# A change to a kernel

A Trainium2 kernel in raw Bass. Each change is traced through the code before it is run; then its result is given, and at the end why.

## The inputs

From the reference program:

~~~python
kernel_name = 'mk_conv_preact_d1_conv_nhwc1024_a5e183'
_drawn_inputs = setup_inputs
def setup_inputs(seed: int = 0):
    np.random.seed(seed)
    _w = jnp.asarray
    def _rec_inputs():
        import jax
        import jax.numpy as jnp
        _gk = jax.random.key(seed)
        x = -0.0002928 + 1 * jax.random.normal(jax.random.fold_in(_gk, 1), (2, 16, 128, 1024), jnp.float32)
        return x
    x = _rec_inputs()
    def _L0_conv_setup():
        import jax, jax.numpy as jnp
        import numpy as np
        EMBED_DIM = 1024
        NUM_HEADS = 16
        LB_HEADS = 8
        LA_HEADS = 8
        HEAD_DIM = EMBED_DIM // NUM_HEADS
        def _masked_attention(xf, Wq, Wk, Wv, lookahead):
            q = jnp.einsum('bnd,hed->bhne', xf, Wq)
            k = jnp.einsum('bnd,hed->bhne', xf, Wk)
            v = jnp.einsum('bnd,hed->bhne', xf, Wv)
            scale = 1.0 / jnp.sqrt(jnp.asarray(q.shape[-1], q.dtype))
            s = jnp.einsum('bhqe,bhke->bhqk', q, k) * scale
            n = s.shape[-1]
            i = jnp.arange(n)
            mask = i[:, None] <= i[None, :] if lookahead else i[:, None] >= i[None, :]
            s = jnp.where(mask, s, jnp.finfo(s.dtype).min)
            p = jax.nn.softmax(s, axis=-1)
            return jnp.einsum('bhqk,bhke->bhqe', p, v)
        key = jax.random.key(seed)
        ks = jax.random.split(key, 8)
        B, T, F, D = (2, 16, 128, EMBED_DIM)
        def xavier(k, shape):
            fan_out, fan_in = (shape[-2], shape[-1])
            lim = float(np.sqrt(6.0 / (fan_in + fan_out)))
            return jax.random.uniform(k, shape, jnp.float32, -lim, lim)
        return {'x': jax.random.normal(ks[0], (B, T, F, D), jnp.float32), 'Wq_lb': xavier(ks[1], (LB_HEADS, HEAD_DIM, D)), 'Wk_lb': xavier(ks[2], (LB_HEADS, HEAD_DIM, D)), 'Wv_lb': xavier(ks[3], (LB_HEADS, HEAD_DIM, D)), 'Wq_la': xavier(ks[4], (LA_HEADS, HEAD_DIM, D)), 'Wk_la': xavier(ks[5], (LA_HEADS, HEAD_DIM, D)), 'Wv_la': xavier(ks[6], (LA_HEADS, HEAD_DIM, D)), 'Wo': xavier(ks[7], (D, D))}
    _L0_conv_all = _L0_conv_setup()
    _L0_conv_in = {k: v for k, v in _L0_conv_all.items() if k in ('Wq_lb', 'Wk_lb', 'Wv_lb', 'Wq_la', 'Wk_la', 'Wv_la', 'Wo', )}
    del _L0_conv_all
    return {
        "x": x,
        "L0_conv_Wq_lb": _L0_conv_in["Wq_lb"],
        "L0_conv_Wk_lb": _L0_conv_in["Wk_lb"],
        "L0_conv_Wv_lb": _L0_conv_in["Wv_lb"],
        "L0_conv_Wq_la": _L0_conv_in["Wq_la"],
        "L0_conv_Wk_la": _L0_conv_in["Wk_la"],
        "L0_conv_Wv_la": _L0_conv_in["Wv_la"],
        "L0_conv_Wo": _L0_conv_in["Wo"],
    }
def setup_inputs(seed=0):
    import zlib
    import numpy as np
    out = dict(_drawn_inputs(seed))
    spreads = {}
    factors = {}
    for name, (base, spread) in spreads.items():
        noise = np.random.default_rng([zlib.crc32(name.encode()), seed]).standard_normal(out[name].shape)
        drawn = base * np.exp(spread * noise) if base else spread * noise
        out[name] = jnp.asarray(drawn.astype(out[name].dtype))
    for name, factor in factors.items():
        out[name] = (out[name] * factor).astype(out[name].dtype)
    return out
~~~

## The kernel

This version passes the check below. Parts that the changes do not touch are left out, as marked.

~~~python
# ... lines 1 to 3 stand in the diff
F32 = mybir.dt.float32
F32R = mybir.dt.float32r
BF16 = mybir.dt.bfloat16
ALU = mybir.AluOpType
ACT = mybir.ActivationFunctionType
AX = mybir.AxisListType
P = 128
B = 2
T = 2048
D = 1024
E = 64
HEADS = 8
KINDS = 2
LB, LA = 0, 1
G_HEADS = KINDS * B * HEADS
NC = D // P
NQ = 512
GROUP = 32
GN_EPS = 1e-5
SCALE = float(E) ** -0.5
MASKED = -1.0e30
# ... lines 25 to 28 left out
BLOCKS = 16
PAIR_BLOCKS = 8
V_RAWS = 4
TOK = T // P
V_TILES = PAIR_BLOCKS * (T // NQ)
TILES_KIND = V_TILES + TOK
HALF = T // 2
X_UNITS = 2 * NC
# ... lines 37 to 43 stand in the diff
        def sem(name):
            return ctx.enter_context(nc.semaphore(name))
        xh = sb("xh", [P, NC, T], F32R)
        xl = sb("xl", [P, NC, T], F32R)
        xs = sb("xs", [P, X_SLOTS, HALF])
        w_raw = sb("w_raw", [P, D])
        wh = sb("wh", [P, 2, NC, P], F32R)
        wl = sb("wl", [P, 2, NC, P], F32R)
        stage_h = sb("stage_h", [P, 2, NQ], F32R)
        stage_l = sb("stage_l", [P, 2, NQ], F32R)
        average = sb("average", [P, P])
        stats = sb("stats", [P, NC, T // NQ, 6])
# ... lines 56 to 64 left out
        with nc.sbuf_tensor("x_first", [P, X_PLACES - X_SLOTS, HALF], F32) as x_first:
            pass
        vh = sb("vh", [P, NC, NQ], F32R)
        vl = sb("vl", [P, NC, NQ], F32R)
        bank = [ctx.enter_context(nc.psum_tensor(f"proj{n}", [P, NQ], F32)) for n in range(8)]
        x_loaded = [sem(f"x_loaded{n}") for n in range(X_PLACES)]
        w_loaded = sem("w_loaded")
        v_loaded = [sem(f"wv_loaded{n}") for n in range(V_RAWS)]
# ... lines 73 to 83 left out
        x_high = sem("x_high")
        x_low_pool = sem("x_low_pool")
        x_low_dve = sem("x_low_dve")
        x_counted = sem("x_counted")
        w_high = sem("w_high")
        w_low = sem("w_low")
        v_high = sem("wv_high")
        v_low = sem("wv_low")
# ... lines 92 to 99 stand in the diff
                for u in range(2):
                    body(2 * m + u, u, True)
            if final:
                for u in range(2):
                    body(2 * turns + u, u, False)
        def tile(b, kind, t):
            return (b * KINDS + kind) * TILES_KIND + t
        def raw(b, kind, n):
            return 2 + (b * KINDS + kind) * PAIR_BLOCKS + n
        def unit(b, h):
            return (h // 2, h % 2) if b == 0 else (h % NC, h // NC)
        def columns(half):
# ... lines 112 to 127 left out
        block = ctx.enter_context(nc.Block())
        @block.sync
        def _(sp):
            def load_w(src, r):
                reached(sp, w_low, r)
                sp.dma_start(w_raw[:, :], src).then_inc(w_loaded, 16)
            def load_x(b, again, h):
                if b == 0 and h >= X_PLACES:
                    wait_x_low(sp, 0, h - X_PLACES)
                elif b == 1 and h < X_SLOTS:
                    sp.wait_ge(v_low, again * V_RAWS + h + 1)
                elif b == 1 and again:
                    wait_x_low(sp, 1, h - X_SLOTS)
                elif b == 1:
                    sp.wait_ge(x_counted, X_UNITS + h - X_SLOTS + 1)
                c, half = unit(b, h)
                sp.dma_start(staged(place(b, h)), xT[b, c][:, columns(half)]).then_inc(x_loaded[place(b, h)], 16)
            def load_v(b, kind):
                for k in range(V_RAWS):
                    if (b, kind) == (0, LA):
                        sp.wait_ge(x_counted, 2 * X_UNITS - X_SLOTS + k + 1)
                    elif kind == LA:
                        sp.wait_ge(v_low, 2 * V_RAWS + k + 1)
                    else:
                        wait_x_low(sp, b, X_UNITS - X_SLOTS + k)
                    sp.dma_start(xs[:, k, :], wv[kind, k]).then_inc(v_loaded[k], 16)
            def store(high, low, t, n):
                slot = t % 2
                for dst, stage, done, stored in ((high, stage_h, out_high, stored_h), (low, stage_l, out_low, stored_l)):
                    sp.wait_ge(done, n + 1)
                    sp.dma_start(dst, stage[:, slot, :].bitcast(F32)).then_inc(stored[slot], 16)
            def load_later(b, kind, n):
                later = (n + (kind * PAIR_BLOCKS + 2)) % BLOCKS
                load_w(wqk[bass.ds(later, 1)].rearrange("a p d -> (a p) d"), n + raw(b, kind, 0))
            def store_qk(b, kind, n, q, position):
                row = n // 4 * (B * 4) + n % 4 + (kind * 2 * B + b) * 4
                store(*(kept[bass.ds(row, 1), :, q * NQ:(q + 1) * NQ].rearrange("a p t -> (a p) t")
                        for kept in (qk_h, qk_l)), q, position)
            for h in range(X_UNITS):
                load_x(0, False, h)
                if h in (1, 3):
                    load_w(wqk[h // 2], h // 2)
            for b in range(B):
                for kind in range(KINDS):
                    def one(n, u, more, b=b, kind=kind):
                        if more:
                            load_later(b, kind, n)
                        for q in range(T // NQ):
                            store_qk(b, kind, n, q, n * 4 + tile(b, kind, q))
                    if kind == LB:
# ... lines 178 to 181 left out
                        for at, t in enumerate(FIRST_ORDER):
# ... lines 183 to 190 left out
                        one(1, 1, True)
                        if b == 0:
                            for h in range(X_SLOTS):
                                load_x(1, True, h)
                    blocks(sp, b == B - 1 and kind == KINDS - 1, one)
                    for t in range(TOK):
                        heads = slice((kind * B + b) * HEADS, (kind * B + b + 1) * HEADS)
                        if b == 0 and kind == LB:
# ... lines 199 to 210 stand in the diff
            eng.tensor_tensor(xl[:, c, columns(half)], staged(place(b, h)), xh[:, c, columns(half)].bitcast(F32),
                              ALU.subtract).then_inc(done, 1)
        @block.gpsimd
        def _(pool):
            for h in range(X_UNITS):
# ... lines 216 to 221 stand in the diff
            def product(t, c, of):
                u, q = t // 4, t % 4
                for w, x in of:
                    last = nc.tensor.matmul(bank[t][:, :], w[:, u, c, :], x[:, c, q * NQ:(q + 1) * NQ],
                                            start=(c == 0 and w is wh and x is xh), stop=(c == NC - 1 and w is wl))
                return last
            def sum_mean(k, chunks):
                pe.wait_ge(channel_ready, k + 1)
# ... lines 230 to 236 left out
            def first_blocks_of_all():
# ... lines 238 to 241 left out
                for c in range(NC):
                    for half, tiles in enumerate((FIRST_ORDER[:4], FIRST_ORDER[4:7])):
                        wait_x_low(pe, 0, 2 * c + half)
                        for k, t in enumerate(tiles):
                            last = product(t, c, products)
                            if c == NC - 1:
                                last.then_inc(tile_done, 1)
# ... lines 249 to 255 left out
                last.then_inc(tile_done, 1)
            def first_blocks_again():
                pe.wait_ge(w_low, raw(1, LB, 0))
                for at, t in enumerate(FIRST_ORDER):
                    pe.wait_ge(out_low, tile(1, LB, 0) - 8 + t + 1)
# ... lines 261 to 264 left out
                    last.then_inc(tile_done, 1)
            pe.wait_ge(average_ready, 5)
            for b in range(B):
                for kind in range(KINDS):
                    def one(n, u, more, b=b, kind=kind):
                        pe.wait_ge(w_low, n + (raw(b, kind, 0) - 1))
                        for q in range(T // NQ):
                            ahead = 5 if u == 0 and q >= 2 else 7
                            reached(pe, out_low, n * 4 + (tile(b, kind, q) - ahead))
                            cols = slice(q * NQ, (q + 1) * NQ)
                            for c in range(NC):
                                for w, x in products:
                                    last = nc.tensor.matmul(
                                        bank[4 * u + q][:, :], w[:, u, c, :], x[:, c, cols],
                                        start=(c == 0 and w is wh and x is xh),
                                        stop=(c == NC - 1 and w is wl))
                            last.then_inc(tile_done, 1)
                    if kind == LB:
# ... lines 283 to 286 left out
                    blocks(pe, b == B - 1 and kind == KINDS - 1, one)
                    pe.wait_ge(v_low, (b * KINDS + kind + 1) * V_RAWS)
                    for t in range(TOK):
                        if (b, kind) == (0, LA):
                            if t == 1:
                                pe.wait_ge(out_low, tile(b, kind, V_TILES))
# ... lines 293 to 297 left out
                        pe.wait_ge(out_low, tile(b, kind, V_TILES + t) - 7)
                        cols = slice(t * P, (t + 1) * P)
                        for c in range(NC):
                            for x, w in ((xh, vh), (xh, vl), (xl, vh)):
                                last = nc.tensor.matmul(bank[t % 8][:, :], x[:, c, cols], w[:, c, :],
                                                        start=(c == 0 and x is xh and w is vh),
                                                        stop=(c == NC - 1 and x is xl))
                        last.then_inc(tile_done, 1)
        def split_block(eng, high, u, r, freed):
            reached(eng, tile_done, freed)
# ... lines 308 to 315 left out
        def split_v(eng, high, b, kind):
            reached(eng, tile_done, tile(b, kind, 0))
            for k in range(V_RAWS):
                r = b * KINDS + kind
                cs = slice(2 * k, 2 * k + 2)
                src = xs[:, k, :].rearrange("p (c e) -> p c e", c=2)
                if high:
# ... lines 323 to 325 left out
                    eng.activation(vh[:, cs, :], src, ACT.Copy).then_inc(v_high, 1)
                else:
                    eng.wait_ge(v_high, r * V_RAWS + k + 1)
                    eng.tensor_tensor(vl[:, cs, :], src, vh[:, cs, :].bitcast(F32),
                                      ALU.subtract).then_inc(v_low, 1)
        def high_out(eng, t, n):
            slot = t % 2
            eng.wait_ge(tile_done, n + 1)
            reached(eng, stored_h[slot], n // 2 * 16)
            reached(eng, out_low, n - 1)
            eng.activation(stage_h[:, slot, :], bank[t % 8][:, :], ACT.Copy).then_inc(out_high, 1)
        def low_out(eng, t, n):
            slot = t % 2
            eng.wait_ge(out_high, n + 1)
            reached(eng, stored_l[slot], n // 2 * 16)
            eng.tensor_tensor(stage_l[:, slot, :], bank[t % 8][:, :], stage_h[:, slot, :].bitcast(F32),
                              ALU.subtract).then_inc(out_low, 1)
        def weights_and_tiles(eng, high, b, between):
            part_out = high_out if high else low_out
            for kind in range(KINDS):
                def one(n, u, more, b=b, kind=kind):
                    for q in range(T // NQ):
# ... lines 348 to 350 left out
                if kind == LB:
                    for at, t in enumerate(FIRST_ORDER):
                        between(kind, "first", at)
# ... lines 354 to 361 left out
                blocks(eng, b == B - 1 and kind == KINDS - 1, one)
                for t in range(TOK):
                    between(kind, "before", t)
                    part_out(eng, t, tile(b, kind, V_TILES + t))
                    between(kind, "behind", t)
        AGAIN = {8: (0, 1), 9: (2, 3), 11: (4, 5), 12: (6, 7)}
        @block.scalar
        def _(act):
            def high_x(b, h):
# ... lines 371 to 375 left out
                else:
                    act.wait_ge(x_normal, NC + h + 1)
                    act.wait_ge(tile_done, tile(0, LA, V_TILES + (half + 1) * TOK // 2))
                nc.scalar.activation(xh[:, c, columns(half)], staged(place(b, h)), ACT.Copy).then_inc(x_high, 1)
# ... lines 380 to 383 left out
            def between_first(kind, at, t):
                if kind == LA and at == "before" and t == 5:
                    root(NC, slice(0, NC))
                if kind == LA and at == "before" and t in AGAIN:
                    for h in AGAIN[t]:
                        high_x(1, h)
            def between_second(kind, at, t):
                if at == "first" and t < 2:
# ... lines 392 to 406 left out
        def _(dve):
            def count_x(b, h):
# ... lines 409 to 411 left out
                for q in range(2):
                    last = nc.vector.bn_stats(stats[:, c, 2 * half + q, :], staged(n)[:, q * NQ:(q + 1) * NQ])
# ... lines 414 to 445 left out
            def between_first(kind, at, t):
                if kind == LB and at == "before":
                    count_x(1, t)
                if kind == LA and at == "before":
# ... lines 450 to 456 left out
                        inverted(NC, slice(0, NC))
                    for h in AGAIN.get(t, ()):
                        normal_x(1, h)
                if kind == LA and at == "behind":
                    if t in AGAIN:
                        low_x(dve, 1, AGAIN[t][1], x_low_dve)
                    if t in (13, 14):
# ... lines 464 to 469 stand in the diff
                            normal_x(1, h)
                        if h % 2:
                            low_x(dve, 1, h, x_low_dve)
            nc.vector.memset(average[:, :], 0.0).then_inc(average_ready, 1)
            dve.wait_ge(average_ready, 1)
            for k in range(P // GROUP):
                part = slice(k * GROUP, (k + 1) * GROUP)
                nc.vector.memset(average[part, part], 1.0 / GROUP).then_inc(average_ready, 1)
# ... lines 478 to 498 left out
STAGES = T // NQ
S_TILES = 40
# ... lines 501 to 503 left out
PAIRS = G_HEADS // 2
RR = T // 16
JP = 8
# ... lines 507 to 514 left out
LOAD_TILE = (2, 5, 8, 11, 15)
# ... lines 516 to 520 left out
def score_tile(kind, t):
# ... lines 522 to 526 left out
    qb, j = (s, t) if kind == LB else (STAGES - 1 - s, TOK - 1 - t)
    if over < 0:
        return s, t, qb, j, 0, NQ, None
    if kind == LB:
        return s, t, qb, j, over * P, NQ - over * P, over * P
    return s, t, qb, j, 0, NQ - over * P, NQ - (over + 1) * P
def max_unit(kind, n):
# ... lines 534 to 538 left out
    keys = (4 * s + r + 1) * P
    lo, hi = m * NQ, min(keys, (m + 1) * NQ)
    diagonal = keys - P if hi == keys else None
    if kind == LB:
        return s, r, m, 4 * s + r, lo, hi - lo, diagonal
    return (s, r, m, TOK - 1 - 4 * s - r, T - hi, hi - lo,
            None if diagonal is None else T - keys)
def slots(has_next, has_before):
    plan = []
    for t in range(S_TILES):
# ... lines 549 to 555 left out
        for s, at in DIVIDE_SLOT.items():
# ... lines 557 to 559 left out
        for s, at in LEAVE_SLOT.items():
            if at == t and (has_before or s < 3):
                plan.append(("leave", False, s))
        for (part, half), at in ROUND_SLOT.items():
            if at == t and has_before:
                plan.append(("round " + part, False, half))
        for n, at in OP_SLOT.items():
            if at == t and has_before:
                plan.append(("project", False, n))
        for half, at in ADD_SLOT.items():
            if at == t and has_before:
                plan.append(("add", False, half))
        for w, at in WO_SLOT.items():
            if at == t and not has_before:
                plan.append(("weights", False, w))
        plan.append(("values", False, t))
    return plan
def prologue():
    return ([("max", False, n) for n in range(4)] + [("diagonal", False, 0), ("shift", False, 0)]
            + [("max", False, n) for n in range(4, 12)] + [("diagonal", False, 1),
# ... lines 580 to 631 stand in the diff
        max_ready = sem("max_ready")
        diagonal_made = sem("diagonal_made")
        row_ready = sem("row_ready")
        shift_ready = sem("shift_ready")
        scored = sem("scored")
        exp_done = sem("exp_done")
        high_act = sem("high_act")
        high_dve = sem("high_dve")
# ... lines 640 to 650 left out
        def pairs(eng, body):
            for i in range(PAIRS):
                after = i + 1 - (i + 1 == PAIRS)
                body(i, LB if i < PAIRS // 2 else LA,
                     None if i + 1 == PAIRS else LB if after < PAIRS // 2 else LA)
        def heads(eng, do):
            for step, _, n in prologue():
                do(step, LB, 0, 0, n)
# ... lines 659 to 669 left out
            for step in ("leave", "invert", "spread", "divide"):
                do(step, LA, PAIRS, 0, 3)
            for part, half in ROUND_SLOT:
                do("round " + part, None, PAIRS, 0, half)
            for half in range(2):
                for n in range(12 * half, 12 * half + 12):
                    do("project", None, PAIRS, 0, n)
                do("add", None, PAIRS, 0, half)
# ... lines 678 to 710 left out
        def low_part(eng, done, kind, i, p, n):
            part = slice(0, score_tile(kind, n % S_TILES)[5])
            wait_high(eng, i, p, n)
            reached(eng, weighed, count(i, p, S_TILES, n - 3))
            eng.tensor_tensor(p_low[:, n % 4, part], probs[:, n % 4, part],
                              p_high[:, n % 4, part].bitcast(F32), ALU.subtract).then_inc(done, 1)
        def first_head(i, p):
            return isinstance(i, int) and (i, p) == (0, 0)
        def put_diagonal(eng, i, p, n):
            eng.wait_ge(max_ready, count(i, p, STAGES, n + 1))
            reached(eng, row_ready, count(i, p, STAGES, n))
            eng.tensor_tensor(diagonal[:, :, :],
                              eye[:, :].bitcast(F32).rearrange("p (a q) -> p a q", a=1).broadcast_to([P, 4, P]),
                              minus_max[:, n % 2, :].rearrange("p (r a) -> p r a", a=1)
                              .bitcast(F32).broadcast_to([P, 4, P]), ALU.mult).then_inc(diagonal_made, 1)
        block = ctx.enter_context(nc.Block())
        @block.sync
        def _(sp):
            def load_head(i, p, kind, during=None):
                row = i + kind * PAIRS // 2
                def at(tile):
# ... lines 732 to 744 stand in the diff
                                 kept[bass.ds(2 * i + p, 1)].rearrange("a p t e -> (a p) t e")).then_inc(v_loaded[p], 16)
            def residual(g, half):
                reached(sp, stored[half], g * 16)
                sp.dma_start(res[:, half, :], x_res[bass.ds(g, 1)].rearrange("a p d -> (a p) d")
                             [:, half * NQ:(half + 1) * NQ]).then_inc(res_loaded[half], 16)
            def rows_out(g, half):
# ... lines 751 to 757 stand in the diff
                    if of is not None:
# ... lines 759 to 764 stand in the diff
                                         wo[:, w // 2, (w % 2) * NQ:(w % 2 + 1) * NQ]).then_inc(wo_loaded[w % 2], 16)
                        sp.wait_ge(wo_split, WO_UNITS)
                        for half in range(2):
                            residual(0, half)
                    if p == 1 or not isinstance(i, int) or i > 0:
                        before = 2 * i + (p - 1)
                        for half in range(2):
                            rows_out(before, half)
                            residual(before + 1, half)
            pairs(sp, pair)
            for half in range(2):
                rows_out(G_HEADS - 1, half)
            for half in range(2):
# ... lines 778 to 800 stand in the diff
                nc.gpsimd.memset(v[:, p, :, 3 * E:VC].bitcast(F32), 0.0).then_inc(cleared, 1)
            def do(step, kind, i, p, n):
                if step == "scores" and n % 4 in LOW_POOL:
                    low_part(pool, low_pool, kind, i, p, n)
            heads(pool, do)
        @block.scalar
        def _(act):
            def do(step, kind, i, p, n):
# ... lines 809 to 815 stand in the diff
                    cols = score_tile(kind, n)[5]
                    act.wait_ge(scored, count(i, p, S_TILES, n + 1))
                    wait_low(act, i, p, n - 4)
                    nc.scalar.activation(probs[:, n % 4, 0:cols], scores[n % 2][:, 0:cols], ACT.Exp,
                                         scale=SCALE).then_inc(exp_done, 1)
                    if n % 4 in HIGH_ACT:
                        reached(act, weighed, count(i, p, S_TILES, n - 3))
                        nc.scalar.activation(p_high[:, n % 4, 0:cols], scores[n % 2][:, 0:cols], ACT.Exp,
                                             scale=SCALE).then_inc(high_act, 1)
                elif step == "leave":
# ... lines 826 to 828 left out
                    nc.scalar.activation(acc_s[:, :].rearrange("p (a j r) -> p a j r", a=2, j=JP),
                                         acc[n % 2][:, :].rearrange("p (r j a) -> p a j r", j=JP, a=2),
                                         ACT.Copy).then_inc(acc_copied, 1)
                elif step == "weights":
                    act.wait_ge(wo_loaded[n % 2], 16 * (n // 2 + 1))
                    nc.scalar.activation(wo_h[:, n // 2, (n % 2) * NQ:(n % 2 + 1) * NQ], res[:, n % 2, :],
                                         ACT.Copy).then_inc(wo_high, 1)
                elif step == "round high":
                    act.wait_ge(o_ready, count(i, p, STAGES, 0))
                    reached(act, projected, count(i, p, 2, -2))
                    js = slice(n * JP // 2, (n + 1) * JP // 2)
                    nc.scalar.activation(o_high[:, js, :], o_full[:, js, :], ACT.Copy).then_inc(o_high_ready, 1)
# ... lines 841 to 850 stand in the diff
            def div_kind(kind, i, p, n):
                if n == 3 and p == 0 and isinstance(i, int) and i == PAIRS // 2:
                    return LB
                return kind
            def both_parts(kind, i, p, n):
                if n % 4 in HIGH_DVE:
                    cols = score_tile(kind, n % S_TILES)[5]
                    dve.wait_ge(exp_done, count(i, p, S_TILES, n + 1))
                    reached(dve, weighed, count(i, p, S_TILES, n - 3))
                    nc.vector.tensor_copy(p_high[:, n % 4, 0:cols],
                                          probs[:, n % 4, 0:cols]).then_inc(high_dve, 1)
                if n % 4 in LOW_DVE:
                    low_part(dve, low_dve, kind, i, p, n)
            def do(step, kind, i, p, n):
                if step == "diagonal":
                    put_diagonal(dve, i, p, n)
                elif step == "max":
                    s, r, m, _, key, cols, square = max_unit(kind, n)
                    bank_of = turn_bank("max", i, p, n)
                    dve.wait_ge(max_scored, count(i, p, M_UNITS, n + 1))
                    if square is not None:
                        own = bank_of[:, square - key:square - key + P]
                        nc.vector.tensor_tensor(own, own, (beyond if kind == LB else below)[:, :].bitcast(F32),
                                                ALU.add).then_inc(max_masked, 1)
                        dve.wait_ge(max_masked, count(i, p, 4 * STAGES, 4 * s + r + 1))
                    at = r if kind == LB else 3 - r
                    nc.vector.tensor_reduce(part_max[:, s % 2, at, m:m + 1], bank_of[:, 0:cols],
# ... lines 878 to 885 left out
                elif step == "values" and n == S_TILES - 1 - AHEAD:
                    if isinstance(i, int) and (i, p) == (PAIRS - 1, 1):
                        both_parts(kind, i, p, S_TILES - 1)
                elif step == "weights":
                    part = (slice(None), n // 2, slice((n % 2) * NQ, (n % 2 + 1) * NQ))
                    dve.wait_ge(wo_high, n + 1)
                    nc.vector.tensor_tensor(wo_l[part], res[:, n % 2, :], wo_h[part].bitcast(F32),
                                            ALU.subtract).then_inc(wo_split, 1)
                elif step == "invert":
# ... lines 895 to 897 left out
                    nc.vector.transpose(inv[:, :], acc_s[E:P, :]).then_inc(divide_step, 1)
# ... lines 899 to 901 left out
                elif step == "spread":
                    steps = divided(i, p, n)
                    dve.wait_ge(divide_step, steps + 2)
                    nc.vector.transpose(inv[:, :], inv_c[:, :].rearrange("e (b c) -> e b c", c=1)
                                        .broadcast_to([E, NQ // 32, 32])).then_inc(divide_step, 1)
                elif step == "divide":
# ... lines 908 to 910 left out
                    qb = n if div_kind(kind, i, p, n) == LB else STAGES - 1 - n
                    rows = slice(qb * NQ // 16, (qb + 1) * NQ // 16)
                    for a in range(2):
                        sums, by = (x.rearrange("e (a j r) -> e a j r", j=JP, a=2)[:, a]
                                    for x in (acc_s[0:E, :], inv[:, :]))
                        last = nc.vector.tensor_tensor(o_full[a * E:(a + 1) * E, :, rows], sums, by, ALU.mult)
                    last.then_inc(o_ready, 1)
                elif step == "round low":
                    dve.wait_ge(o_high_ready, count(i, p, 2, n - 1))
                    js = slice(n * JP // 2, (n + 1) * JP // 2)
                    nc.vector.tensor_tensor(o_low[:, js, :], o_full[:, js, :], o_high[:, js, :].bitcast(F32),
                                            ALU.subtract).then_inc(o_low_ready, 1)
                elif step == "add":
# ... lines 924 to 926 left out
                    nc.vector.tensor_tensor(res[:, half, :], rows_bank[:, :], res[:, half, :],
                                            ALU.add).then_inc(added, 1)
            heads(dve, do)
        @block.tensor
        def _(pe):
            pe.wait_ge(consts, 5)
            def do(step, kind, i, p, n):
                if step == "max":
                    _, _, _, qc, key, cols, _ = max_unit(kind, n)
                    if n == 0:
# ... lines 937 to 944 stand in the diff
                    pe.wait_ge(diagonal_made, count(i, p, STAGES, n + 1))
                    wait_turn(pe, "shift", i, p, n)
                    nc.tensor.matmul(turn_bank("shift", i, p, n)[:, :], v[:, 0, 0, E:E + 1].broadcast_to([P, P]), diagonal[:, :, :],
                                     start=True, stop=True).then_inc(row_ready, 1)
                elif step == "scores":
                    s, at, qb, j, col, cols, square = score_tile(kind, n)
                    if n == 0:
                        pe.wait_ge(second_loaded[p], 32 * (i + 1))
                    if at == 0:
                        pe.wait_ge(shift_ready, count(i, p, STAGES, s + 1))
                    if (n - 2) % 4 in HIGH_ACT:
                        wait_one(pe, high_act, HIGH_ACT, i, p, n - 2)
                    else:
                        reached(pe, exp_done, count(i, p, S_TILES, n - 1))
# ... lines 959 to 969 stand in the diff
                    first, final = at == 0, at == 4 * (s + 1) - 1
                    if n == 0:
                        pe.wait_ge(v_loaded[p], 32 * (i + 1))
                    if first:
                        reached(pe, acc_copied, count(i, p, STAGES, s - 1))
                    wait_low(pe, i, p, n)
                    high, low = p_high[:, n % 4, 0:cols], p_low[:, n % 4, 0:cols]
                    sums = acc[s % 2]
                    nc.tensor.matmul(sums[:, col:col + cols], v[:, p, j, 0:P], high, start=first, stop=False,
                                     skip_group_check=True)
                    nc.tensor.matmul(sums[0:E + 1, col:col + cols], v[:, p, j, P:VC], high, start=False,
                                     stop=False, skip_group_check=True)
                    nc.tensor.matmul(sums[:, col:col + cols], v[:, p, j, 0:P], low, start=False, stop=final,
                                     skip_group_check=True).then_inc(weighed, 1)
                elif step == "project":
# ... lines 985 to 989 left out
                    cols = slice(half * NQ, (half + 1) * NQ)
                    products = [(j, o, w) for j in range(JP)
                                for o, w in ((o_high, wo_h), (o_high, wo_l), (o_low, wo_h))]
                    for k in range(piece * 2, piece * 2 + 2):
                        j, o, w = products[k]
                        last = nc.tensor.matmul(rows_bank[:, :], o[:, j, :], w[:, j, cols],
                                                start=(k == 0), stop=(k == 23))
                    if piece == 11:
# ... lines 998 to 1005 stand in the diff
    from concourse.bass_utils import run_bass_kernel_spmd as run
    def f32(a):
        return np.asarray(a)
    nc = bacc.Bacc("TRN2", target_bir_lowering=False, num_devices=1)
    x = f32(inputs["x"])
    tokens = x.reshape(B, T, D)
    weights = {w: f32(inputs[f"L0_conv_{w}"]) for w in
               ("Wq_lb", "Wk_lb", "Wv_lb", "Wq_la", "Wk_la", "Wv_la", "Wo")}
    qk = np.stack([weights[w].reshape(4, P, NC, P) for w in ("Wq_lb", "Wk_lb", "Wq_la", "Wk_la")])
    v = np.stack([weights[w].reshape(NQ, V_RAWS, 2, P) for w in ("Wv_lb", "Wv_la")])
    arrays = {
        "xT": tokens.transpose(0, 2, 1).reshape(B, NC, P, T),
        "x_res": tokens.reshape(B, KINDS, HEADS, P, D).transpose(1, 0, 2, 3, 4).reshape(G_HEADS, P, D),
        "wqk": qk.transpose(0, 1, 4, 3, 2).reshape(BLOCKS, P, D),
        "wv": v.transpose(0, 2, 4, 3, 1).reshape(KINDS, V_RAWS, P, D),
        "wo": weights["Wo"].reshape(D, JP, P).transpose(2, 1, 0),
    }
    arrays = {k: np.ascontiguousarray(a) for k, a in arrays.items()}
    ins = {k: nc.dram_tensor(k, a.shape, F32, kind="ExternalInput").ap() for k, a in arrays.items()}
    qk_h, qk_l = (nc.dram_tensor(name, (G_HEADS, P, T), F32, kind="Internal").ap() for name in ("qk_h", "qk_l"))
    v_h, v_l = (nc.dram_tensor(name, (G_HEADS, P, TOK, E), F32, kind="Internal").ap() for name in ("v_h", "v_l"))
    out = nc.dram_tensor("out", (G_HEADS, P, D), F32, kind="ExternalOutput").ap()
    build(nc, ins["xT"], ins["x_res"], ins["wqk"], ins["wv"], ins["wo"], qk_h, qk_l, v_h, v_l, out)
    result = run(nc, [arrays], core_ids=[0])
    rows = result.results[0]["out"].reshape(KINDS, B, HEADS, P, D).transpose(1, 0, 2, 3, 4)
    return rows.reshape(x.shape)
~~~

## The check

Each version is built for the chip and then run in the instruction-level simulator with its race detector on. The run must end, and the outputs must be finite and agree with the reference within bounds. A version can fail by a data race, a semaphore race, a deadlock, NaN or inf, wrong values, a read of memory that it has not written, or a refusal by the build. The simulator fills memory that was never written with NaN and refuses most reads of bytes that still belong to an earlier tile.

## Change 1, to the kernel above

~~~diff
--- before.py
+++ after.py
@@ -1,3 +1,4 @@
+import math
 from contextlib import ExitStack
 import concourse.bass as bass
 from concourse import mybir
@@ -37,7 +38,7 @@
 X_SLOTS = 4
 X_PLACES = 12
 FIRST_ORDER = (0, 1, 4, 5, 2, 3, 6, 7)
-def project(nc, xT, wqk, wv, qk_h, qk_l, v_h, v_l):
+def project(nc, xT, wqk, wv, qk_h, qk_l, v_h, v_l, first, stored_h, stored_l):
     with ExitStack() as ctx:
         def sb(name, shape, dt=F32):
             return ctx.enter_context(nc.sbuf_tensor(name, shape, dt))
@@ -92,8 +93,6 @@
         tile_done = sem("tile_done")
         out_high = sem("out_high")
         out_low = sem("out_low")
-        stored_h = [sem(f"stored_h{n}") for n in range(2)]
-        stored_l = [sem(f"stored_l{n}") for n in range(2)]
         def blocks(eng, final, body):
             turns = PAIR_BLOCKS // 2 - final
             with eng.Fori(1, turns) as m:
@@ -199,12 +198,16 @@
                             load_x(1, False, t)
                         store(*(kept[heads, :, t, :].rearrange("h p e -> p h e") for kept in (v_h, v_l)),
                               t, tile(b, kind, V_TILES + t))
+                        if (b, kind, t) == (B - 1, LA, 1):
+                            sp.wait_ge(v_low, B * KINDS * V_RAWS)
+                            sp.wait_ge(tile_done, tile(b, kind, V_TILES))
+                            for s in (*stored_h, *stored_l):
+                                sp.wait_ge(s, 16 * (tile(b, kind, V_TILES) // 2))
+                            first.load(sp)
                         if b == 0 and kind == LA and t in (9, 10, 12, 13):
                             h = X_SLOTS + (9, 10, 12, 13).index(t) * 2
                             load_x(1, True, h)
                             load_x(1, True, h + 1)
-            for s in (*stored_h, *stored_l):
-                sp.wait_ge(s, 16 * (B * KINDS * TILES_KIND // 2))
         def low_x(eng, b, h, done):
             c, half = unit(b, h)
             eng.wait_ge(x_high, b * X_UNITS + h + 1)
@@ -216,6 +219,8 @@
                 low_x(pool, 0, h, x_low_pool)
             for h in range(0, X_UNITS, 2):
                 low_x(pool, 1, h, x_low_pool)
+            pool.wait_ge(tile_done, tile(B - 1, LA, V_TILES))
+            first.constants(pool)
         @block.tensor
         def _(pe):
             products = ((wh, xh), (wh, xl), (wl, xh))
@@ -464,6 +469,8 @@
                         for h in range(2 * t - 18, 2 * t - 16):
                             normal_x(1, h)
             def between_second(kind, at, t):
+                if kind == LA and at == "behind" and t == 8:
+                    first.round_constants(dve)
                 if at == "first" and t < 2:
                     for h in range(X_UNITS - 8 + 4 * t, X_UNITS - 4 + 4 * t):
                         if t:
@@ -580,52 +587,87 @@
                ("shift", False, 1)]
             + [("max", False, n) for n in range(12, M_AHEAD)]
             + [("scores", False, t) for t in range(AHEAD)])
-def attend(nc, x_res, wo, qk_h, qk_l, v_h, v_l, out):
+VC = 3 * E + 1
+class First:
+    def __init__(self, nc, ctx, room, qk_h, qk_l):
+        self.columns = 0
+        def sb(name, shape, dt=F32):
+            self.columns += math.prod(shape[1:])
+            return room.enter_context(nc.sbuf_tensor(name, shape, dt))
+        def sem(name):
+            return ctx.enter_context(nc.semaphore(name))
+        self.nc, self.qk_h, self.qk_l = nc, qk_h, qk_l
+        self.wo_h = sb("wo_h", [P, JP, D], F32R)
+        self.wo_l = sb("wo_l", [P, JP, D], F32R)
+        second = [sb(name + "_1", [P, T], F32R) for name in ("q1", "k1", "q2", "k2")]
+        self.v = sb("v", [P, 2, TOK, VC], F32R)
+        self.probs = sb("probs", [P, 4, NQ])
+        first = [sb(name + "_0", [P, T], F32R) for name in ("q1", "k1", "q2", "k2")]
+        self.q1, self.k1, self.q2, self.k2 = zip(first, second)
+        self.eye = sb("eye", [P, P], F32R)
+        self.below = sb("below", [P, P], F32R)
+        self.beyond = sb("beyond", [P, P], F32R)
+        self.made = sb("made", [P, 3 * P])
+        self.first_loaded = [sem(f"first_loaded{p}") for p in range(2)]
+        self.second_loaded = [sem(f"second_loaded{p}") for p in range(2)]
+        self.eye_made = sem("eye_made")
+        self.consts = sem("consts")
+    def load(self, sp):
+        for dst, loaded, kept, key in (
+                (self.q1[0][0:E], self.first_loaded, self.qk_h, 0), (self.k1[0][0:E], self.first_loaded, self.qk_h, 1),
+                (self.q1[0][E:P], self.first_loaded, self.qk_h, 0), (self.k1[0][E:P], self.first_loaded, self.qk_l, 1),
+                (self.q2[0][0:E], self.second_loaded, self.qk_l, 0), (self.k2[0][0:E], self.second_loaded, self.qk_h, 1)):
+            sp.dma_start(dst.bitcast(F32), kept[key * B * 4, 0:E, :]).then_inc(loaded[0], 16)
+    def constants(self, pool):
+        nc, made = self.nc, self.made
+        for n in range(3):
+            nc.gpsimd.memset(made[:, n * P:(n + 1) * P], 0.0).then_inc(self.eye_made, 1)
+        pool.wait_ge(self.eye_made, 3)
+        nc.gpsimd.affine_select(out=made[:, 0:P], in_=made[:, 0:P], compare_op=ALU.not_equal, fill=1.0,
+                                base=0, pattern=[[-1, P]], channel_multiplier=1).then_inc(self.eye_made, 1)
+        nc.gpsimd.affine_select(out=made[:, P:2 * P], in_=made[:, P:2 * P], compare_op=ALU.is_ge, fill=MASKED,
+                                base=0, pattern=[[1, P]], channel_multiplier=-1).then_inc(self.consts, 1)
+        nc.gpsimd.affine_select(out=made[:, 2 * P:3 * P], in_=made[:, 2 * P:3 * P], compare_op=ALU.is_ge, fill=MASKED,
+                                base=0, pattern=[[-1, P]], channel_multiplier=1).then_inc(self.consts, 1)
+    def round_constants(self, dve):
+        dve.wait_ge(self.eye_made, 4)
+        dve.wait_ge(self.consts, 2)
+        for n, made in enumerate((self.eye, self.below, self.beyond)):
+            self.nc.vector.tensor_copy(made[:, :], self.made[:, n * P:(n + 1) * P]).then_inc(self.consts, 1)
+def attend(nc, x_res, wo, qk_h, qk_l, v_h, v_l, out, first, stored_h, stored_l):
     with ExitStack() as ctx:
         def sb(name, shape, dt=F32):
             return ctx.enter_context(nc.sbuf_tensor(name, shape, dt))
         def sem(name):
             return ctx.enter_context(nc.semaphore(name))
-        q1 = sb("q1", [P, 2, T], F32R)
-        q2 = sb("q2", [P, 2, T], F32R)
-        k1 = sb("k1", [P, 2, T], F32R)
-        k2 = sb("k2", [P, 2, T], F32R)
-        VC = 3 * E + 1
-        v = sb("v", [P, 2, TOK, VC], F32R)
-        probs = sb("probs", [P, 4, NQ])
+        sb("room_of_first", [P, first.columns])
+        o_high = sb("o_high", [P, JP, RR], F32R)
+        o_low = sb("o_low", [P, JP, RR], F32R)
+        res = sb("res", [P, 2, NQ])
+        q1, q2, k1, k2, v, probs = first.q1, first.q2, first.k1, first.k2, first.v, first.probs
+        wo_h, wo_l, eye, below, beyond = first.wo_h, first.wo_l, first.eye, first.below, first.beyond
+        first_loaded, second_loaded, consts = first.first_loaded, first.second_loaded, first.consts
         p_high = sb("p_high", [P, 4, NQ], F32R)
         p_low = sb("p_low", [P, 4, NQ], F32R)
         acc_s = sb("acc_s", [P, NQ])
         inv_c = sb("inv_c", [E, NQ // 32])
         inv = sb("inv", [E, NQ])
         o_full = sb("o_full", [P, JP, RR])
-        o_high = sb("o_high", [P, JP, RR], F32R)
-        o_low = sb("o_low", [P, JP, RR], F32R)
-        wo_h = sb("wo_h", [P, JP, D], F32R)
-        wo_l = sb("wo_l", [P, JP, D], F32R)
-        res = sb("res", [P, 2, NQ])
         part_max = sb("part_max", [P, 2, 4, 4])
         minus_max = sb("minus_max", [P, 2, 4], F32R)
-        eye = sb("eye", [P, P], F32R)
         diagonal = sb("diagonal", [P, 4, P], F32R)
-        below = sb("below", [P, P], F32R)
-        beyond = sb("beyond", [P, P], F32R)
         def bank(name):
             return ctx.enter_context(nc.psum_tensor(name, [P, NQ], F32))
         scores = [bank(f"scores{n}") for n in range(2)]
         turning = [bank(f"turning{n}") for n in range(3)]
         acc = [bank(f"acc{n}") for n in range(2)]
         rows_bank = bank("rows")
-        first_loaded = [sem(f"first_loaded{p}") for p in range(2)]
-        second_loaded = [sem(f"second_loaded{p}") for p in range(2)]
         v_loaded = [sem(f"v_loaded{p}") for p in range(2)]
         wo_loaded = [sem(f"wo_loaded{n}") for n in range(2)]
         wo_high = sem("wo_high")
         wo_split = sem("wo_split")
         res_loaded = [sem(f"res_loaded{n}") for n in range(2)]
         cleared = sem("cleared")
-        eye_made = sem("eye_made")
-        consts = sem("consts")
         max_scored = sem("max_scored")
         max_masked = sem("max_masked")
         max_read = sem("max_read")
@@ -732,13 +774,15 @@
                     if during is not None:
                         sp.wait_ge(weighed, count(*during, S_TILES, tile))
                 for dst, loaded, kept, key, tile in (
-                        (q1[0:E], first_loaded, qk_h, False, LOAD_TILE[0]), (k1[0:E], first_loaded, qk_h, True, None),
-                        (q1[E:P], first_loaded, qk_h, False, LOAD_TILE[1]), (k1[E:P], first_loaded, qk_l, True, None),
-                        (q2[0:E], second_loaded, qk_l, False, LOAD_TILE[2]), (k2[0:E], second_loaded, qk_h, True, None)):
+                        (q1[p][0:E], first_loaded, qk_h, False, LOAD_TILE[0]), (k1[p][0:E], first_loaded, qk_h, True, None),
+                        (q1[p][E:P], first_loaded, qk_h, False, LOAD_TILE[1]), (k1[p][E:P], first_loaded, qk_l, True, None),
+                        (q2[p][0:E], second_loaded, qk_l, False, LOAD_TILE[2]), (k2[p][0:E], second_loaded, qk_h, True, None)):
                     if tile is not None:
                         at(tile)
                     src = kept[bass.ds(row + key * (B * 4), 1), p * E:(p + 1) * E, :].rearrange("a e t -> (a e) t")
-                    sp.dma_start(dst[:, p, :].bitcast(F32), src).then_inc(loaded[p], 16)
+                    sp.dma_start(dst.bitcast(F32), src).then_inc(loaded[p], 16)
+                load_values(i, p, at)
+            def load_values(i, p, at):
                 for cols, kept, tile in ((slice(0, E), v_h, LOAD_TILE[3]), (slice(2 * E, 3 * E), v_l, LOAD_TILE[4])):
                     at(tile)
                     sp.dma_start(v[:, p, :, cols].bitcast(F32),
@@ -751,7 +795,7 @@
                 sp.wait_ge(added, g * 2 + (half + 1))
                 sp.dma_start(out[bass.ds(g, 1)].rearrange("a p d -> (a p) d")[:, half * NQ:(half + 1) * NQ],
                              res[:, half, :]).then_inc(stored[half], 16)
-            load_head(0, 0, LB)
+            load_values(0, 0, at=lambda tile: None)
             def pair(i, kind, then):
                 for p in range(2):
                     of = kind if p == 0 else then
@@ -759,6 +803,8 @@
                         load_head(*((i, 1) if p == 0 else (i + 1, 0)), of,
                                   None if first_head(i, p) else (i, p))
                     if isinstance(i, int) and i == 0 and p == 0:
+                        for s in (*stored_h, *stored_l):
+                            sp.wait_ge(s, 16 * (B * KINDS * TILES_KIND // 2))
                         for w in range(WO_UNITS):
                             reached(sp, wo_split, w - 1)
                             sp.dma_start(res[:, w % 2, :],
@@ -778,23 +824,12 @@
                 sp.wait_ge(stored[half], 16 * G_HEADS)
         @block.gpsimd
         def _(pool):
-            nc.gpsimd.memset(probs[:, 0, 0 * P:1 * P], 0.0).then_inc(eye_made, 1)
-            nc.gpsimd.memset(probs[:, 0, 1 * P:2 * P], 0.0).then_inc(eye_made, 1)
-            nc.gpsimd.memset(probs[:, 0, 2 * P:3 * P], 0.0).then_inc(eye_made, 1)
-            pool.wait_ge(eye_made, 3)
-            nc.gpsimd.affine_select(out=probs[:, 0, 0 * P:1 * P], in_=probs[:, 0, 0 * P:1 * P], compare_op=ALU.not_equal, fill=1.0,
-                                    base=0, pattern=[[-1, P]], channel_multiplier=1).then_inc(eye_made, 1)
-            nc.gpsimd.affine_select(out=probs[:, 0, 1 * P:2 * P], in_=probs[:, 0, 1 * P:2 * P], compare_op=ALU.is_ge, fill=MASKED,
-                                    base=0, pattern=[[1, P]], channel_multiplier=-1).then_inc(consts, 1)
-            nc.gpsimd.affine_select(out=probs[:, 0, 2 * P:3 * P], in_=probs[:, 0, 2 * P:3 * P], compare_op=ALU.is_ge, fill=MASKED,
-                                    base=0, pattern=[[-1, P]], channel_multiplier=1).then_inc(consts, 1)
-            pool.wait_ge(consts, 2)
             for p in range(2):
-                nc.gpsimd.memset(q2[E:P, p, :].bitcast(F32), 0.0).then_inc(cleared, 1)
-                nc.gpsimd.memset(k2[E:P, p, :].bitcast(F32), 0.0).then_inc(cleared, 1)
+                nc.gpsimd.memset(q2[p][E:P, :].bitcast(F32), 0.0).then_inc(cleared, 1)
+                nc.gpsimd.memset(k2[p][E:P, :].bitcast(F32), 0.0).then_inc(cleared, 1)
             pool.wait_ge(cleared, 4)
             for p in range(2):
-                nc.gpsimd.memset(k2[E:E + 1, p, :].bitcast(F32), 1.0).then_inc(cleared, 1)
+                nc.gpsimd.memset(k2[p][E:E + 1, :].bitcast(F32), 1.0).then_inc(cleared, 1)
             pool.wait_ge(cleared, 6)
             for p in range(2):
                 nc.gpsimd.memset(v[:, p, :, E:2 * E].bitcast(F32), 1.0).then_inc(cleared, 1)
@@ -809,7 +844,7 @@
                 if step == "shift":
                     act.wait_ge(row_ready, count(i, p, STAGES, n + 1))
                     qb = n if kind == LB else STAGES - 1 - n
-                    nc.scalar.activation(q2[E:E + 1, p, qb * NQ:(qb + 1) * NQ],
+                    nc.scalar.activation(q2[p][E:E + 1, qb * NQ:(qb + 1) * NQ],
                                          turn_bank("shift", i, p, n)[E:E + 1, :],
                                          ACT.Copy).then_inc(shift_ready, 1)
                 elif step == "scores":
@@ -841,10 +876,6 @@
             heads(act, do)
         @block.vector
         def _(dve):
-            dve.wait_ge(eye_made, 4)
-            dve.wait_ge(consts, 2)
-            for n, made in enumerate((eye, below, beyond)):
-                nc.vector.tensor_copy(made[:, :], probs[:, 0, n * P:(n + 1) * P]).then_inc(consts, 1)
             dve.wait_ge(consts, 5)
             def divided(i, p, n):
                 return count(i, p, 3 * STAGES, 3 * n) if n < 3 else count(i, p, 3 * STAGES, -3)
@@ -937,8 +968,8 @@
                         pe.wait_ge(first_loaded[p], 64 * (i + 1))
                     wait_turn(pe, "max", i, p, n)
                     to = turn_bank("max", i, p, n)
-                    nc.tensor.matmul(to[:, 0:cols], q1[:, p, qc * P:(qc + 1) * P],
-                                     k1[:, p, key:key + cols], start=True, stop=True).then_inc(max_scored, 1)
+                    nc.tensor.matmul(to[:, 0:cols], q1[p][:, qc * P:(qc + 1) * P],
+                                     k1[p][:, key:key + cols], start=True, stop=True).then_inc(max_scored, 1)
                 elif step == "shift":
                     if first_head(i, p) and n == 0:
                         pe.wait_ge(cleared, 10)
@@ -959,11 +990,11 @@
                     keys = slice(j * P, (j + 1) * P)
                     queries = slice(qb * NQ + col, qb * NQ + col + cols)
                     to = scores[n % 2]
-                    nc.tensor.matmul(to[:, 0:cols], k1[:, p, keys], q1[:, p, queries], start=True, stop=False)
+                    nc.tensor.matmul(to[:, 0:cols], k1[p][:, keys], q1[p][:, queries], start=True, stop=False)
                     if square is not None:
                         nc.tensor.matmul(to[:, square - col:square - col + P], eye[:, :],
                                          (below if kind == LB else beyond)[:, :], start=False, stop=False)
-                    nc.tensor.matmul(to[:, 0:cols], k2[:, p, keys], q2[:, p, queries],
+                    nc.tensor.matmul(to[:, 0:cols], k2[p][:, keys], q2[p][:, queries],
                                      start=False, stop=True).then_inc(scored, 1)
                 elif step == "values":
                     s, at, _, j, col, cols, _ = score_tile(kind, n)
@@ -998,8 +1029,12 @@
                         last.then_inc(projected, 1)
             heads(pe, do)
 def build(nc, xT, x_res, wqk, wv, wo, qk_h, qk_l, v_h, v_l, out):
-    project(nc, xT, wqk, wv, qk_h, qk_l, v_h, v_l)
-    attend(nc, x_res, wo, qk_h, qk_l, v_h, v_l, out)
+    with ExitStack() as ctx:
+        stored_h, stored_l = ([ctx.enter_context(nc.semaphore(f"stored_{part}{n}")) for n in range(2)] for part in "hl")
+        with ExitStack() as room:
+            first = First(nc, ctx, room, qk_h, qk_l)
+        project(nc, xT, wqk, wv, qk_h, qk_l, v_h, v_l, first, stored_h, stored_l)
+        attend(nc, x_res, wo, qk_h, qk_l, v_h, v_l, out, first, stored_h, stored_l)
 def kernel(**inputs):
     import numpy as np
     import concourse.bacc as bacc
~~~

### Trace

1. The hunks in order.
   - `import math`; new `project` arguments. The `stored_h`/`stored_l` semaphores move to `build`.
   - sp: the closing store waits go. After the V store at (b, kind, t) = (1, LA, 1) come waits and `first.load(sp)`.
   - Pool: a wait on `tile_done`, then `first.constants`. DVE: `first.round_constants` behind V tile 8.
   - Class `First`: tensors allocated in `room` and freed before `project`, with semaphores kept alive.
   - `attend`: `room_of_first`, then `o_high`, `o_low`, `res`; q and k become per-p tensors.
   - sp in `attend`: only `load_values(0, 0)` at the start; the store waits move to pair 0, p 0.
   - The constant code leaves the pool and DVE of `attend`; operands are renamed.

2. Layout of `First`, bytes per partition:
   - `wo_h` 0..32768, `wo_l` ..65536, and the four `_1` tensors ..98304.
   - `v` is 2*16*193*4 = 24704, so ..123008. `probs` ..131200.
   - `q1_0` ..139392, `k1_0` ..147584, `q2_0` ..155776, `k2_0` ..163968.
   - `eye`, `below` and `beyond` ..165504, `made` ..167040.

   Layout of `project` from the same base:
   - `xh` ..65536, `xl` ..131072, `xs` ..147456, `w_raw` ..151552.
   - `wh` ..159744, `wl` ..167936, `stage_h` ..172032, `stage_l` ..176128.

   The early loads therefore land on `xs`, `w_raw`, `wh` and `wl`, and the constants land on `wl` alone. None reaches `xl` or the stages. Every size here is a multiple of 128 bytes, so ordinary padding moves nothing.

3. Are `xs`, `w_raw`, `wh` and `wl` dead when `first.load` issues? sp waits `v_low` at 2*2*4 = 16. The last low part reads `xs` and follows `v_high`, so both readers of `xs` have finished. sp waits `tile_done` at tile(1, LA, 32) = 3*48+32 = 176, which is every tile before the last V section. The last weight block was multiplied by then. Its `w_low` precedes those matmuls, so `w_raw` has been read as well. The final block is called with `more` False, so no later raw load follows. What remains is V tiles 176 to 191, which use `xh`, `xl`, `vh`, `vl` and the stages. The overlay is free.

4. Do the qk rows exist in DRAM when loaded? The waits are 16*(176//2) = 1408 on each of four semaphores. At that point slot 0 has been issued n = 176 and slot 1 has been issued n = 177, their 89th stores. The Trainium skill's DMA page warns that two transfers in flight on one semaphore can fill each other's count, so could the 89th store supply part of 1408? `high_out` for n = 176 has `reached(eng, stored_h[slot], n // 2 * 16)` = 1408 before it writes the stage, and sp issues that store only after `out_high`. `low_out` does likewise. The first 88 stores had landed before the 89th was issued. All qk tiles, row 0 and row 8 among them, are in place.

5. Can that sp point hang? Store t = 1 already waited for `out_low` of n = 177. That tile follows `v_low` 16 and `tile_done` 176, and the store counts rise without sp. The remaining V stores only come a little later. No cycle arises.

6. Do the early loads match what `load_head(0, 0, LB)` did? There row = 0 + key*8 and partitions 0:64. The new source is `kept[key * B * 4, 0:E, :]`, also 0 and 8, over 0:E. The six destinations and their `qk_h`/`qk_l` sources agree one for one. Increments are 4*16 = 64 on `first_loaded[0]` and 32 on `second_loaded[0]`, against PE waits of 64*(i+1) and 32*(i+1) at i = 0. `zip(first, second)` yields (q1_0, q1_1), (k1_0, k1_1), (q2_0, q2_1), (k2_0, k2_1), in the order of the assignment.

7. Constants. Pool waits `tile_done` 176 and then zeroes three pieces of `made`, bytes 165504..167040 inside `wl`. PE reads of `wl` are finished, and its writer is ordered through `w_low` and PE. `eye_made` reaches 3 before the selects, then 4; `consts` reaches 2. At V tile 8 DVE waits 4 and 2, copies into `eye`, `below` and `beyond`, and brings `consts` to 5. Pool depends on nothing from DVE after that point, so DVE cannot block it. PE and DVE in `attend` wait for 5. The operands are SBUF only and legal for Pool and Vector. The call that binds `between_second` to b = 1 is left out; the name and its companion for b = 0 fit that use.

8. Writes at the start of `attend`. Pool's memsets of `q2[p][E:P]` and `k2[p][E:P]` touch partitions 64..127, while the loads of `q2` and `k2` possibly still in flight write 0..63: disjoint. `cleared` still counts 4, 6, 10. Removing `pool.wait_ge(consts, 2)` drops the ordering for the old scratch in `probs`, which pool no longer writes. `q1_1` or `v` landing on `xh` and `xl` relies on the end of the project block. The old code also loaded q1 over `xh` there without another wait, so the block's closing synchronisation carries engine work.

9. DMA stores are another matter: the old closing waits covered the last stage reads, and they are now later. What in `attend` lies over 167936..176128? The room ends at 167040, so `o_high` is 167040..171136, `o_low` ..175232, `res` ..179328. Exactly these three cover the stages; `p_high` begins at 179328.
   - `res` is first written by the `wo` loads, which sp issues after `sp.wait_ge(s, 16 * 96)`.
   - `o_high` is written in "round high", which needs `has_before`. Act ran the "weights" steps in head 0 first, each behind `wo_loaded`, issued after those waits.
   - `o_low` is written by DVE, which waited `wo_high` in its own "weights" steps.

   Each writer follows the end of the stores.

10. Do the DRAM reads before the moved wait touch rows still being stored? `load_values(0, 0)` reads v head 0, and `load_head(0, 1)` reads qk rows 0 and 8 and v head 1. V heads 0 and 1 belong to b = 0, LB, tiles 32..47, inside the first 176 that sp waited for. Head 2 and later load after the 1536 wait. Tile n = 191 makes 96 stores per slot, so 1536 is reachable.

11. Names and space. `VC`, `JP`, `T` and `TOK` are module names set before use. `first` inside PE's `do` is local to that function. Freed handles are used later as `x_first` already is. Attend total: 179328 + 16384 + 2048 + 64 + 2048 + 4096 + 128 + 32 + 2048 = 206176, against about 208 KiB; 1536 more than before for `made`.

12. Riskiest is the set of trailing stage stores that outlive `project`, under `o_high`, `o_low` and `res`; the wait for 1536 ahead of the `wo` loads closes it through `wo_loaded` and `wo_high`. Next is the early q/k load over `xs` and the weights, closed by `v_low` 16 and `tile_done` 176. No fault was found; the forecast is a pass, with residual doubt about the left-out lines.

Verdict before the run: it passes the check (chance of passing: 88 in 100).

### Result

The version passed the check. It also gave the right result on a Trainium2 chip.

## Why change 1 passed

A near version failed with a data race:

~~~text
RaceCondition: Single-core race (core 0)
WRITE(p_high) without proper synchronization with prior op READ(stage_h) that updates stored_h0 to 1536, but this WRITE only waited on stored_h0 >= 1520. The prior op is SDMA packets on HWDGE queue of SP (qSPDynamicHW) engines 0,1,2,3,4,5,6,7,8,9,10,11,12,13,14,15 (#482 on engine 0).
Prior Instruction I-1140 :  SP DMACopy wait:S[out_high]>=191 out=[dt.float32@v_h_set+3146624:[[1024, 128], [131072, 8], [1, 64]]] in=[dt.float32@stage_h_set:[[1024, 128], [64, 8], [1, 64]]] queue=qSPDynamicHW mode=Copy oob_is_err=True cce_op=AluOpType.bypass single_packet=False ant_dge_precooked=True  update:S[stored_h0]+=16
[cut]
~~~

From that version to this one:

~~~diff
--- before.py
+++ after.py
@@ -642,4 +642,7 @@
             return ctx.enter_context(nc.semaphore(name))
         sb("room_of_first", [P, first.columns])
+        o_high = sb("o_high", [P, JP, RR], F32R)
+        o_low = sb("o_low", [P, JP, RR], F32R)
+        res = sb("res", [P, 2, NQ])
         q1, q2, k1, k2, v, probs = first.q1, first.q2, first.k1, first.k2, first.v, first.probs
         wo_h, wo_l, eye, below, beyond = first.wo_h, first.wo_l, first.eye, first.below, first.beyond
@@ -651,7 +654,4 @@
         inv = sb("inv", [E, NQ])
         o_full = sb("o_full", [P, JP, RR])
-        o_high = sb("o_high", [P, JP, RR], F32R)
-        o_low = sb("o_low", [P, JP, RR], F32R)
-        res = sb("res", [P, 2, NQ])
         part_max = sb("part_max", [P, 2, 4, 4])
         minus_max = sb("minus_max", [P, 2, 4], F32R)
@@ -800,11 +800,10 @@
                 for p in range(2):
                     of = kind if p == 0 else then
-                    if (i, p) == (PAIRS // 2 - 1, 1):
-                        for s in (*stored_h, *stored_l):
-                            sp.wait_ge(s, 16 * (B * KINDS * TILES_KIND // 2))
                     if of is not None:
                         load_head(*((i, 1) if p == 0 else (i + 1, 0)), of,
                                   None if first_head(i, p) else (i, p))
                     if isinstance(i, int) and i == 0 and p == 0:
+                        for s in (*stored_h, *stored_l):
+                            sp.wait_ge(s, 16 * (B * KINDS * TILES_KIND // 2))
                         for w in range(WO_UNITS):
                             reached(sp, wo_split, w - 1)
~~~

The likeliest break was the trailing stage stores. `project` no longer ends with the waits on `stored_h` and `stored_l`, so DMA reads of `stage_h` and `stage_l` can still be in flight when `attend` begins. By the declared sizes, `room_of_first` ends at byte 167040 and the stages occupy 167936 to 176128. In this version `o_high`, `o_low` and `res` lie from 167040 to 179328, so they alone cover the stages. `sp.wait_ge(s, 16 * (B * KINDS * TILES_KIND // 2))`, 1536, now stands before the `wo` loads into `res`. `wo_loaded` and then `wo_high` carry that order to the Scalar and Vector engines before they write `o_high` and `o_low`.

The near version placed `p_high` straight after the room, from 167040, over the stages, and held the 1536 wait until `(i, p) == (PAIRS // 2 - 1, 1)`. Its message names the pair: a write of `p_high` against the store's read of `stage_h`, with 1520 waited and 1536 needed. 1520 is 16*95, the count before slot 0's 96th store. The rule comes from the message and the code: a compute engine's write over bytes that a DMA reads must follow that DMA's completion, here 1536 on `stored_h0`. The DMA skill page agrees that only the full count means a DMA is done.

The trace in hindsight. The forecast was right. Step 9 decided it: it found the three tensors over the stages and followed the 1536 wait through `wo_loaded` and `wo_high`; the near version's race confirms that this was the live risk. Steps 3 to 5 recount correctly: 176, 16 and 1408. Step 8 is false in two details: by step 2's bytes `q1_1` and `v` lie over `xl` alone, and the old load of `q1` did follow a wait, since the removed lines held sp for 1536 on every store semaphore. Better support for its conclusion is the old Pool code, which wrote `probs` at the start of `attend` with no printed wait on the last matmuls. Step 7 rested on the left-out call that binds `between_second`, step 8 on the block's closing synchronisation, and step 9 on left-out lines that place the "weights" steps on each engine. The pass settles these for the simulator, and the right result on the chip agrees for that run.

To carry over. When the final waits for DMA stores move past the end of a phase, list by bytes every tensor of the next phase that covers the stores' source, and follow each one's first write back to the full completion count.
